# A change to a kernel

A Trainium2 kernel in raw Bass. Each change is traced through the code before it is run; then its result is given, and at the end why.

## The inputs

From the reference program:

~~~python
kernel_name = 'mk_seq_postln_d1_jaxref_r2_f7d420'
~~~

The reference program's inputs, by name, type and shape:

~~~text
L0_attn_x: float32 [16, 1024, 512]
L0_attn_Wqkv: float32 [1536, 512]
L0_attn_bqkv: float32 [1536]
L0_attn_gq: float32 [512]
L0_attn_gk: float32 [512]
L0_attn_Wout: float32 [512, 512]
L0_attn_bout: float32 [512]
L0_attn_gout: float32 [512]
L0_ffn_W_r: float32 [512, 512]
L0_ffn_W_k: float32 [512, 512]
L0_ffn_W_v: float32 [512, 512]
L0_ffn_mu_r: float32 [512]
L0_ffn_mu_k: float32 [512]
~~~

## The kernel

This version passes the check below. Parts that the changes do not touch are left out, as marked.

~~~python
from contextlib import ExitStack
import numpy as np
import concourse.bass as bass
from concourse import mybir
ALU = mybir.AluOpType
ACT = mybir.ActivationFunctionType
F32 = mybir.dt.float32
F32R = mybir.dt.float32r
P = 128
HEADS = 16
RMS_EPS = 1.1920929e-07
EPS_LIN = 1e-06
LN_EPS = 1e-05
def need(eng, sem, count):
    if not isinstance(count, int) or count > 0:
        eng.wait_ge(sem, count)
def f32(ap):
    return ap.bitcast(F32)
def postnorm_layer(nc, x, w_qkv, b_qkv, g_qk, w_out, b_out, g_out, w_r, w_k, w_v, mu_r, mu_k,
                   rope_cos, rope_sin, identity, out, y_mid):
    TOKENS, D = x.shape
    L = rope_cos.shape[0]
    KC = D // P
    DH = D // HEADS
    HF = DH // 2
    HC = P // DH
    NC = HEADS // HC
    EW = DH + 1
    TILES = TOKENS // P
    TB = L // P
    assert TB % 2 == 0 and TILES % TB == 0
    BT = 4
    BLK = BT * P
    BLOCKS = TOKENS // BLK
    BPB = L // BLK
    assert BPB == 2
    ctx = ExitStack()
    def sb(scope, name, shape, dt=F32):
        return scope.enter_context(nc.sbuf_tensor(name, shape, dt))
    def sem(name):
        return ctx.enter_context(nc.semaphore(name))
    with ctx:
        WR, WKF, WVF = range(3)
        wb_hi = sb(ctx, "wb_hi", [P, 3, KC, D], F32R)
        wb_lo = sb(ctx, "wb_lo", [P, 3, KC, D], F32R)
        ln_eps = sb(ctx, "ln_eps", [P, 1])
# ... lines 47 to 53 stand in the diff
        with ExitStack() as pa:
            WQ, WK, WV, WO = range(4)
            wa_hi = sb(pa, "wa_hi", [P, 4, KC, D], F32R)
            wa_lo = sb(pa, "wa_lo", [P, 4, KC, D], F32R)
            split = [(wa_hi[:, w], wa_lo[:, w]) for w in range(4)] + [(wb_hi[:, w], wb_lo[:, w]) for w in range(3)]
            rms_eps = sb(pa, "rms_eps", [P, 1])
# ... lines 60 to 63 left out
            psum_t = pa.enter_context(nc.psum_tensor("psum_t", [P, D], F32))
            psum_kv = pa.enter_context(nc.psum_tensor("psum_kv", [P, D], F32))
            psum_n = pa.enter_context(nc.psum_tensor("psum_n", [P, 2, D], F32))
            kv_cols = psum_kv[:, 0:NC * EW].rearrange("p (c e) -> p c e", e=EW)
            bias_qkv = sb(pa, "bias_qkv", [P, 3 * D])
            gain_qk = sb(pa, "gain_qk", [P, 2 * D])
            bias_o = sb(pa, "bias_o", [P, D])
            gain_o = sb(pa, "gain_o", [P, D])
            cos_t = sb(pa, "cos_t", [P, TB, HF])
# ... lines 73 to 79 stand in the diff
            k_raw = sb(pa, "k_raw", [P, D])
            v_raw = sb(pa, "v_raw", [P, D])
            q_g = sb(pa, "q_g", [P, D])
            k_g = sb(pa, "k_g", [P, D])
            q_cos = sb(pa, "q_cos", [P, D])
            q_sin = sb(pa, "q_sin", [P, D])
            k_cos = sb(pa, "k_cos", [P, D])
            k_sin = sb(pa, "k_sin", [P, D])
            q_ring = sb(pa, "q_ring", [P, TB, D])
            q_tile = sb(pa, "q_tile", [P, 2, D])
            k_rot = sb(pa, "k_rot", [P, D])
            k_feat = sb(pa, "k_feat", [P, D])
            v_ext = sb(pa, "v_ext", [P, HEADS, EW])
            squares = sb(pa, "squares", [P, D])
            sum_sq = sb(pa, "sum_sq", [P, 4])
            rms_qk = sb(pa, "rms_qk", [P, 2])
            inv_rms_k = sb(pa, "inv_rms_k", [P, 1])
            eps_q = sb(pa, "eps_q", [P, TB])
            qT_hi = sb(pa, "qT_hi", [P, NC, P], F32R)
            qT_lo = sb(pa, "qT_lo", [P, NC, P], F32R)
            kv_hi = sb(pa, "kv_hi", [P, NC, HC, EW], F32R)
            kv_lo = sb(pa, "kv_lo", [P, NC, HC, EW], F32R)
            den = sb(pa, "den", [P, 2, HEADS])
            attn = sb(pa, "attn", [P, D])
            aT_hi = sb(pa, "aT_hi", [P, KC, P], F32R)
            aT_lo = sb(pa, "aT_lo", [P, KC, P], F32R)
            o_raw = sb(pa, "o_raw", [P, D])
            o_norm = sb(pa, "o_norm", [P, D])
            h_sum = sb(pa, "h_sum", [P, D])
            inv_rms_o = sb(pa, "inv_rms_o", [P, 1])
            stats = sb(pa, "stats", [P, 6])
            mean_var = sb(pa, "mean_var", [P, 2])
# ... lines 112 to 120 stand in the diff
            t_x = sem("t_x")
            t_v = sem("t_v")
            t_a = sem("t_a")
            t_q = sem("t_q")
            t_o = sem("t_o")
# ... lines 126 to 128 left out
            t_n = sem("t_n")
            a_x = sem("a_x")
            a_v = sem("a_v")
            a_kf = sem("a_kf")
            a_a = sem("a_a")
            a_sq = sem("a_sq")
            a_qT = sem("a_qT")
            a_kv = sem("a_kv")
            a_so = sem("a_so")
            a_ro = sem("a_ro")
            a_sk = sem("a_sk")
            a_rms = sem("a_rms")
            a_std = sem("a_std")
            d_x = sem("d_x")
            d_v = sem("d_v")
            d_a = sem("d_a")
            d_q = sem("d_q")
            d_o = sem("d_o")
            d_qp = sem("d_qp")
            d_qT = sem("d_qT")
            d_kv = sem("d_kv")
# ... lines 150 to 152 left out
            d_de = sem("d_de")
            d_dr = sem("d_dr")
            d_at = sem("d_at")
            d_st = sem("d_st")
            d_mv = sem("d_mv")
            d_rk = sem("d_rk")
            d_is = sem("d_is")
            d_y = sem("d_y")
            d_kp = sem("d_kp")
            g_qg = sem("g_qg")
            g_qr = sem("g_qr")
            g_h = sem("g_h")
# ... lines 165 to 247 stand in the diff
                    for c in range(KC):
                        nc.tensor.matmul(psum, lhs_hi[:, c, :], wa_hi[:, w, c, :], start=(c == 0), stop=False)
                        nc.tensor.matmul(psum, lhs_hi[:, c, :], wa_lo[:, w, c, :], start=False, stop=False)
                        last = nc.tensor.matmul(psum, lhs_lo[:, c, :], wa_hi[:, w, c, :], start=False,
                                                stop=(c == KC - 1))
                    return last
                def transposed(src):
                    for c in range(KC):
# ... lines 256 to 303 stand in the diff
                            for g in range(HC):
                                h = c * HC + g
                                last = nc.tensor.matmul(
                                    kv_cols[g * DH:(g + 1) * DH, c, :], k_feat[:, h * DH:(h + 1) * DH],
                                    v_ext[:, h, :], start=(place == "second" and c == 0),
# ... lines 309 to 320 stand in the diff
                        need(pe, d_at, n - TB)
                        for c in range(NC):
                            dst = psum_n[:, c // 2, (c % 2) * HC * EW:(c % 2 + 1) * HC * EW]
                            khi = kv_hi[:, c].rearrange("p g e -> p (g e)")
                            klo = kv_lo[:, c].rearrange("p g e -> p (g e)")
                            nc.tensor.matmul(dst, qT_hi[:, c, :], khi, start=True, stop=False)
                            nc.tensor.matmul(dst, qT_hi[:, c, :], klo, start=False, stop=False)
                            last = nc.tensor.matmul(dst, qT_lo[:, c, :], khi, start=False, stop=True)
                        last.then_inc(t_n, 1)
# ... lines 330 to 379 stand in the diff
                                last = nc.scalar.activation(
# ... lines 381 to 390 stand in the diff
                        act.wait_ge(a_sk, n + 1)
# ... lines 392 to 452 stand in the diff
                        need(dve, g_h, n - TB - 1)
# ... lines 454 to 511 stand in the diff
                pool.memset(rms_eps[:, :], RMS_EPS)
                pool.memset(ln_eps[:, :], LN_EPS)
# ... lines 514 to 550 stand in the diff
            psum_u = pb.enter_context(nc.psum_tensor("psum_u", [P, 2, BLK], F32))
            psum_r = pb.enter_context(nc.psum_tensor("psum_r", [P, 2, D], F32))
            psum_w = pb.enter_context(nc.psum_tensor("psum_w", [P, 2, D], F32))
            y_in = sb(pb, "y_in", [P, 2, BT, D])
# ... lines 555 to 606 left out
            def _(sp):
# ... lines 608 to 610 left out
                def step(m, b, s, first):
                    more = not (isinstance(m, int) and m == BLOCKS)
                    done = not (isinstance(m, int) and m < 2)
                    y_rows = tokens(y_mid, m) if more else None
                    out_rows = tokens(out, m - 2) if done else None
                    used, before = (v if isinstance(v, int) else sp.snap(v) for v in (BT * m - BT, m - 1))
                    if more:
                        need(sp, g_z, used)
                        sp.dma_start(y_in[:, s], y_rows).then_inc(y_loaded[s], 16)
                    if done:
                        sp.wait_ge(d_zo, before)
                        sp.dma_start(out_rows, z_out[:, :, :]).then_inc(out_stored, 16)
                blocks(sp, step)
                sp.wait_ge(d_zo, BLOCKS)
                sp.dma_start(tokens(out, BLOCKS - 1), z_out[:, :, :]).then_inc(out_stored, 16)
                sp.wait_ge(out_stored, 16 * BLOCKS)
            @block.tensor
            def _(pe):
# ... lines 629 to 634 left out
                def step(m, b, s, first):
                    more = not (isinstance(m, int) and m == BLOCKS)
                    if more:
                        pe.wait_ge(y_loaded[s], 16 * b + 16)
                        for c in range(KC):
                            need(pe, a_y, KC * m + c - 1)
                            for t in range(BT):
                                last = nc.tensor.transpose(psum_y[:, c % 2, t * P:(t + 1) * P],
                                                           y_in[:, s, t, c * P:(c + 1) * P], ident[:, :])
                            last.then_inc(t_y, 1)
                    if not first:
                        pe.wait_ge(d_ul, KC * m)
                        for t in range(BT):
                            need(pe, d_z, BT * m - BT + t - 1)
                            tok = slice(t * P, (t + 1) * P)
                            product(psum_w[:, t % 2, :], lambda c: uT_hi[:, c, tok], lambda c: uT_lo[:, c, tok],
                                    lambda c: wb_hi[:, WVF, c, :], lambda c: wb_lo[:, WVF, c, :]).then_inc(t_w, 1)
                    if more:
                        pe.wait_ge(d_ml, 2 * KC * m + KC)
                        for o in range(KC):
                            need(pe, a_ru, KC * m + o - 1)
                            feat = slice(o * P, (o + 1) * P)
                            product(psum_u[:, o % 2, :], lambda c: wb_hi[:, WKF, c, feat],
                                    lambda c: wb_lo[:, WKF, c, feat], lambda c: xk_hi[:, c, :],
                                    lambda c: xk_lo[:, c, :]).then_inc(t_u, 1)
                        pe.wait_ge(d_ml, 2 * KC * m + 2 * KC)
                        for t in range(BT):
                            need(pe, a_g, BT * m + t - 1)
                            tok = slice(t * P, (t + 1) * P)
                            product(psum_r[:, t % 2, :], lambda c: xr_hi[:, c, tok], lambda c: xr_lo[:, c, tok],
                                    lambda c: wb_hi[:, WR, c, :], lambda c: wb_lo[:, WR, c, :]).then_inc(t_r, 1)
                blocks(pe, step)
            @block.scalar
            def _(act):
                def step(m, b, s, first):
                    more = not (isinstance(m, int) and m == BLOCKS)
                    if more:
                        need(act, d_m, 2 * KC * m - 2 * KC)
                        if s == 1:
                            act.wait_ge(a_y, KC * m)
                            nc.scalar.activation(yT[:, 1, :, 0], yT[:, 0, :, BLK], ACT.Copy).then_inc(a_c, 1)
# ... lines 676 to 679 left out
                        for i in range(2 * KC):
# ... lines 681 to 686 left out
                            nc.scalar.activation(hi[:, c, :], mix[:, i % 2, :], ACT.Copy).then_inc(a_mh, 1)
                        need(act, t_w, BT * m)
                        for o in range(KC):
# ... lines 690 to 694 left out
                            nc.scalar.activation(uT_hi[:, o, :], relu_u[:, o % 2, :], ACT.Square).then_inc(a_uh, 1)
# ... lines 696 to 706 left out
            def _(dve):
                dve.wait_ge(zero_set, 1)
                def step(m, b, s, first):
# ... lines 710 to 715 left out
                    for i in range(2 * KC):
                        c = i % KC
                        if more:
# ... lines 719 to 722 left out
                            nc.vector.scalar_tensor_tensor(
                                out=mix[:, i % 2, :], in0=diff[:, c, :], scalar=mu[:, 1 - i // KC, c:c + 1],
                                in1=yT[:, s, c, 0:BLK], op0=ALU.mult, op1=ALU.add).then_inc(d_m, 1)
# ... lines 726 to 737 left out
                    if not first:
                        for t in range(BT):
                            dve.wait_ge(g_z, BT * m - BT + t + 1)
                            nc.vector.bn_stats(z_stats[:, t, :], z[:, t, :]).then_inc(d_zs, 1)
# ... lines 742 to 766 left out
                def step(m, b, s, first):
                    more = not (isinstance(m, int) and m == BLOCKS)
                    if more:
                        need(pool, d_m, 2 * KC * m)
                        if s == 1:
                            pool.wait_ge(a_c, b + 1)
                        for c in range(KC):
                            pool.wait_ge(a_y, KC * m + c + 1)
                            nc.gpsimd.tensor_tensor(diff[:, c, :], yT[:, s, c, 1:BLK + 1], yT[:, s, c, 0:BLK],
                                                    ALU.subtract).then_inc(g_d, 1)
                    if not first:
                        for t in range(BT):
                            pool.wait_ge(d_z, BT * m - BT + t + 1)
                            nc.gpsimd.tensor_tensor(z[:, t, :], z[:, t, :], y_in[:, 1 - s, t, :], ALU.add) \
                                .then_inc(g_z, 1)
                    if more:
                        for o in range(KC):
                            pool.wait_ge(a_ru, KC * m + o + 1)
                            need(pool, d_ul, KC * m + o - 1)
                            nc.gpsimd.tensor_tensor(act_u[:, o % 2, :], relu_u[:, o % 2, :], relu_u[:, o % 2, :],
                                                    ALU.mult).then_inc(g_u, 1)
# ... lines 788 to 790 left out
def kernel(**inputs):
# ... lines 792 to 795 left out
    B, L, D = x.shape
    DH = D // HEADS
# ... lines 798 to 824 left out
    y_mid = nc.dram_tensor("y_mid", (B * L, D), F32, kind="Internal").ap()
# ... lines 826 to 828 left out
~~~

## The check

Each version is built for the chip and then run in the instruction-level simulator with its race detector on. The run must end, and the outputs must be finite and agree with the reference within bounds. A version can fail by a data race, a semaphore race, a deadlock, NaN or inf, wrong values, a read of memory that it has not written, or a refusal by the build. The simulator fills memory that was never written with NaN and refuses most reads of bytes that still belong to an earlier tile. The race detector takes semaphore waits and drains, with what follows from them, as order. Queue order serves between TensorE's matmuls and transposes, except in the row-tile case below; on another engine it does not order a compute instruction's write after an earlier compute instruction's read, whatever the distance. It also counts as data races, when nothing orders them, two engines on one PSUM bank and 32-partition quadrant, reads included; two matmuls from different row tiles of one tiling mode into one bank and quadrant; and two Pool instructions in which different Q7 cores both read or both write the same 16 partitions, the cores being counted from each operand's start partition. A wait on an engine's compute instruction covers its earlier compute instructions. Most reads of SBUF or PSUM bytes last written under another tensor's name are refused, padding included.

## Change 1, to the kernel above

~~~diff
--- before.py
+++ after.py
@@ -47,7 +47,8 @@
         ident = sb(ctx, "ident", [P, P])
         mu = sb(ctx, "mu", [P, 2, KC])
         w_pieces = [w_qkv[:, 0:D], w_qkv[:, D:2 * D], w_qkv[:, 2 * D:3 * D], w_out, w_r, w_k, w_v]
-        weight_in = [sem("weight_in0"), sem("weight_in1")]
+        weight_in = sem("weight_in")
+        ident_in = sem("ident_in")
         const_in = sem("const_in")
         weight_hi = sem("weight_hi")
         weight_done = sem("weight_done")
@@ -73,7 +74,7 @@
             sin_t = sb(pa, "sin_t", [P, TB, DH])
             ones = sb(pa, "ones", [P, HEADS])
             x_in = sb(pa, "x_in", [P, 2, D])
-            x_res = sb(pa, "x_res", [P, 2, D])
+            x_res = sb(pa, "x_res", [P, D])
             xT_hi = sb(pa, "xT_hi", [P, 2, KC, P], F32R)
             xT_lo = sb(pa, "xT_lo", [P, 2, KC, P], F32R)
             q_raw = sb(pa, "q_raw", [P, D])
@@ -112,9 +113,11 @@
             std_h = sb(pa, "std_h", [P, 1])
             inv_std = sb(pa, "inv_std", [P, 1])
             y_out = sb(pa, "y_out", [P, 2, D])
-            w_stage = q_ring[:, :, :].rearrange("p (s c) d -> p s c d", s=2)
+            stage = sb(pa, "stage", [P, KC, D])
+            w_stage = [q_ring[:, 0:KC, :], q_ring[:, KC:2 * KC, :]] + [stage[:, :, :]] * 5
+            CONSTS = 6
             x_loaded = [sem("x_loaded0"), sem("x_loaded1")]
-            res_loaded = [sem("res_loaded0"), sem("res_loaded1")]
+            res_loaded = sem("res_loaded")
             q_fetched = [sem("q_fetched0"), sem("q_fetched1")]
             y_stored = [sem("y_stored0"), sem("y_stored1")]
             consts_set = sem("consts_set")
@@ -165,83 +168,87 @@
             g_kg = sem("g_kg")
             g_kr = sem("g_kr")
             def steps(eng, step):
-                def head(pair, new, old, at_start=False):
+                half = TB // 2
+                def static(n):
+                    t = n % TB
+                    step(n, n // 2, n % 2, t, (t - 1) % TB, ("first", "second")[t] if t < 2 else "inner",
+                         lambda lag: 0 <= n - lag < TILES)
+                def head(batch):
                     for p, place in ((0, "first"), (1, "second")):
-                        step(2 * pair + p, pair, p, p, place, new, old, at_start)
-                def inner(pair0, new, old):
-                    with eng.Fori(1, TB // 2) as r:
+                        step(2 * half * batch + p, half * batch, p, p, (p - 1) % TB, place, lambda lag: True)
+                def inner(batch, has):
+                    with eng.Fori(1, half) as r:
                         for p in (0, 1):
-                            step((2 * pair0 + p) + 2 * r, pair0 + r, p, 2 * r + p, "inner", new, old, False)
-                half = TB // 2
-                head(0, True, False, True)
-                inner(0, True, False)
-                head(half, True, True, True)
-                inner(half, True, True)
+                            step((TB * batch + p) + 2 * r, half * batch + r, p, 2 * r + p, 2 * r + (p - 1),
+                                 "inner", has)
+                static(0)
+                static(1)
+                inner(0, lambda lag: lag < TB)
+                static(TB)
+                static(TB + 1)
+                inner(1, lambda lag: True)
                 with eng.Fori(2, TILES // TB) as batch:
-                    head(batch * half, True, True)
-                    inner(batch * half, True, True)
-                head(TILES // 2, False, True)
-                inner(TILES // 2, False, True)
-                step(TILES + TB, (TILES + TB) // 2, 0, 0, "end", False, False, False)
-            def lagging(place, new, old, at_start):
-                has_prev = (new and not (at_start and not old and place == "first")) or \
-                           (old and not new and place == "first")
-                has_done = (old and not (at_start and place == "first")) or place == "end"
-                return has_prev, has_done
+                    head(batch)
+                    inner(batch, lambda lag: True)
+                static(TILES)
+                static(TILES + 1)
+                inner(TILES // TB, lambda lag: lag >= TB)
+                static(TILES + TB)
+                static(TILES + TB + 1)
+            split_behind = {0: 2, 1: 3, TB: 4, TB + 1: 5, TILES: 6}
             block = pa.enter_context(nc.Block())
             @block.sync
             def _(sp):
-                for w in range(2):
-                    sp.dma_start(w_stage[:, w], w_pieces[w].rearrange("(c p) d -> p c d", p=P)) \
-                        .then_inc(weight_in[w], 16)
-                for dst, src in ((ident[:, :], identity), (mu[:, 0, :], mu_r.rearrange("(c p) -> p c", p=P)),
-                                 (mu[:, 1, :], mu_k.rearrange("(c p) -> p c", p=P)),
-                                 (bias_qkv[:, :], b_qkv.partition_broadcast(P)),
-                                 (gain_qk[:, :], g_qk.partition_broadcast(P)),
-                                 (bias_o[:, :], b_out.partition_broadcast(P)),
-                                 (gain_o[:, :], g_out.partition_broadcast(P)),
-                                 (cos_t[:, :, :], rope_cos.rearrange("(t p) f -> p t f", p=P)),
-                                 (sin_t[:, :, :], rope_sin.rearrange("(t p) f -> p t f", p=P))):
-                    sp.dma_start(dst, src, allow_slow_non_contiguous=True).then_inc(const_in, 16)
-                for w in range(2, 7):
-                    sp.wait_ge(weight_done, w - 1)
-                    sp.dma_start(w_stage[:, w % 2], w_pieces[w].rearrange("(c p) d -> p c d", p=P)) \
-                        .then_inc(weight_in[w % 2], 16)
+                def load_weight(w):
+                    sp.dma_start(w_stage[w], w_pieces[w].rearrange("(c p) d -> p c d", p=P)).then_inc(weight_in, 16)
+                sp.dma_start(ident[:, :], identity).then_inc(ident_in, 16)
+                load_weight(0)
+                consts = ((mu[:, 0, :], mu_r.rearrange("(c p) -> p c", p=P)),
+                          (mu[:, 1, :], mu_k.rearrange("(c p) -> p c", p=P)),
+                          (bias_qkv[:, :], b_qkv.partition_broadcast(P)),
+                          (gain_qk[:, :], g_qk.partition_broadcast(P)),
+                          (cos_t[:, :, :], rope_cos.rearrange("(t p) f -> p t f", p=P)),
+                          (sin_t[:, :, :], rope_sin.rearrange("(t p) f -> p t f", p=P)))
+                assert len(consts) == CONSTS
                 def ahead(count):
                     return count if isinstance(count, int) else sp.snap(count)
                 def rows(dram, first):
-                    return dram[bass.ds(first if isinstance(first, int) else sp.snap(first), P), :]
-                def step(n, pair, p, slot, place, new, old, at_start):
-                    has_prev, has_done = lagging(place, new, old, at_start)
-                    has_y = has_done and not (at_start and place == "second")
-                    x_rows = rows(x, n * P) if new else None
-                    ring_slot = slot if isinstance(slot, int) else sp.snap(slot)
-                    res_rows = rows(x, n * P - (TB + 1) * P) if has_done else None
-                    y_rows = rows(y_mid, n * P - (TB + 2) * P) if has_y else None
-                    m1, m7, m9, m10 = (ahead(n - 1), ahead(n - TB + 1), ahead(n - TB - 1), ahead(n - TB - 2))
-                    if new:
+                    return dram[bass.ds(ahead(first), P), :]
+                def step(n, pair, p, slot, before, place, has):
+                    x_rows = rows(x, n * P) if has(0) else None
+                    ring_slot = ahead(slot)
+                    res_rows = rows(x, n * P - (TB + 1) * P) if has(TB + 1) else None
+                    y_rows = rows(y_mid, n * P - (TB + 2) * P) if has(TB + 2) else None
+                    m1, m9 = ahead(n - 1), ahead(n - TB - 1)
+                    if has(0):
                         need(sp, t_x, m1)
                         sp.dma_start(x_in[:, p, :], x_rows).then_inc(x_loaded[p], 16)
-                    if old:
-                        if at_start:
+                    if isinstance(n, int) and n == 0:
+                        for dst, src in consts:
+                            sp.dma_start(dst, src, allow_slow_non_contiguous=True).then_inc(const_in, 16)
+                        load_weight(1)
+                        load_weight(2)
+                        sp.dma_start(bias_o[:, :], b_out.partition_broadcast(P)).then_inc(y_stored[0], 16)
+                        sp.dma_start(gain_o[:, :], g_out.partition_broadcast(P)).then_inc(y_stored[1], 16)
+                    if has(TB):
+                        if isinstance(n, int) and n <= TB + 1:
                             sp.wait_ge(g_qr, n - TB + 1)
                         else:
                             sp.wait_ge(t_qT, m9)
                         sp.dma_start(q_tile[:, p, :], q_ring[:, ring_slot, :]).then_inc(q_fetched[p], 16)
-                    if has_done:
-                        need(sp, g_h, m10)
-                        sp.dma_start(x_res[:, 1 - p, :], res_rows) \
-                            .then_inc(res_loaded[1 - p], 16)
-                    if has_y:
+                    if has(TB + 1):
+                        need(sp, g_h, m9)
+                        sp.dma_start(x_res[:, :], res_rows).then_inc(res_loaded, 16)
+                    if has(TB + 2):
                         sp.wait_ge(d_y, m9)
-                        sp.dma_start(y_rows, y_out[:, p, :]) \
-                            .then_inc(y_stored[p], 16)
+                        sp.dma_start(y_rows, y_out[:, p, :]).then_inc(y_stored[p], 16)
+                    if isinstance(n, int) and n in split_behind and split_behind[n] < len(w_pieces) - 1:
+                        w = split_behind[n] + 1
+                        sp.wait_ge(weight_done, w)
+                        load_weight(w)
                 steps(sp, step)
-                sp.wait_ge(d_y, TILES)
-                sp.dma_start(y_mid[(TILES - 1) * P:TILES * P, :], y_out[:, (TILES - 1) % 2, :]) \
-                    .then_inc(y_stored[(TILES - 1) % 2], 16)
                 for p in (0, 1):
-                    sp.wait_ge(y_stored[p], 16 * (TILES // 2))
+                    sp.wait_ge(y_stored[p], 16 * (TILES // 2) + 16)
             @block.tensor
             def _(pe):
                 def product(psum, lhs_hi, lhs_lo, w):
@@ -256,48 +263,48 @@
                         last = nc.tensor.transpose(psum_t[:, c * P:(c + 1) * P], src[:, c * P:(c + 1) * P],
                                                    ident[:, :])
                     return last
-                pe.wait_ge(const_in, 16 * 9)
-                def step(n, pair, p, slot, place, new, old, at_start):
-                    has_prev, has_done = lagging(place, new, old, at_start)
-                    if new:
+                def weight_ready(n, at, w):
+                    if isinstance(n, int) and n == at:
+                        pe.wait_ge(weight_done, w + 1)
+                pe.wait_ge(ident_in, 16)
+                def step(n, pair, p, slot, before, place, has):
+                    if has(0):
                         pe.wait_ge(x_loaded[p], 16 * pair + 16)
-                        if old:
-                            need(pe, d_qT, n - TB)
+                        if has(TB + 1):
+                            pe.wait_ge(d_qT, n - TB)
                         else:
                             need(pe, d_x, n)
                         transposed(x_in[:, p, :]).then_inc(t_x, 1)
-                    if has_prev:
+                    if has(1):
                         need(pe, d_v, n - 1)
-                        if at_start and n == 1:
-                            pe.wait_ge(weight_done, WV + 1)
+                        weight_ready(n, 1, WV)
                         product(psum_v[:, :], xT_hi[:, 1 - p], xT_lo[:, 1 - p], WV).then_inc(t_v, 1)
-                    if has_done:
+                    if has(TB + 1):
                         pe.wait_ge(d_at, n - TB)
-                        if new:
+                        if has(0):
                             pe.wait_ge(d_x, n + 1)
                         else:
                             pe.wait_ge(d_qT, n - TB)
                         transposed(attn[:, :]).then_inc(t_a, 1)
-                    if new:
+                    if has(0):
                         pe.wait_ge(d_x, n + 1)
                         need(pe, d_q, n)
-                        if at_start and n == 0:
-                            pe.wait_ge(weight_done, WQ + 1)
+                        weight_ready(n, 0, WQ)
                         product(psum_q[:, :], xT_hi[:, p], xT_lo[:, p], WQ).then_inc(t_q, 1)
-                    if has_done:
+                    if has(TB + 1):
                         pe.wait_ge(d_a, n - TB)
                         need(pe, d_o, n - TB - 1)
+                        weight_ready(n, TB + 1, WO)
                         product(psum_o[:, :], aT_hi, aT_lo, WO).then_inc(t_o, 1)
-                    if old:
+                    if has(TB):
                         pe.wait_ge(q_fetched[p], 16 * pair - 16 * (TB // 2) + 16)
-                        if has_done:
+                        if has(TB + 1):
                             pe.wait_ge(d_a, n - TB)
                         else:
                             pe.wait_ge(d_x, n + 1)
                         transposed(q_tile[:, p, :]).then_inc(t_qT, 1)
-                    if has_prev:
+                    if has(1):
                         pe.wait_ge(a_kf, n)
-                        pe.wait_ge(a_v, n)
                         if place == "second":
                             need(pe, d_kv, n - 1)
                         for c in range(NC):
@@ -309,12 +316,11 @@
                                     stop=(place == "first"), skip_group_check=True,
                                     tile_position=(0, g * DH))
                         last.then_inc(t_kv, 1)
-                    if new:
+                    if has(0):
                         need(pe, d_k, n)
-                        if at_start and n == 0:
-                            pe.wait_ge(weight_done, WK + 1)
+                        weight_ready(n, 0, WK)
                         product(psum_k[:, :], xT_hi[:, p], xT_lo[:, p], WK).then_inc(t_k, 1)
-                    if old:
+                    if has(TB):
                         pe.wait_ge(d_qT, n - TB + 1)
                         if place == "first":
                             pe.wait_ge(d_kv, n)
@@ -330,50 +336,47 @@
                 steps(pe, step)
             @block.scalar
             def _(act):
-                for w in range(7):
-                    act.wait_ge(weight_in[w % 2], 16 * (w // 2) + 16)
-                    nc.scalar.activation(split[w][0], w_stage[:, w % 2], ACT.Copy).then_inc(weight_hi, 1)
-                act.wait_ge(consts_set, 1)
-                def step(n, pair, p, slot, place, new, old, at_start):
-                    has_prev, has_done = lagging(place, new, old, at_start)
-                    if new:
+                def weight_high(w):
+                    act.wait_ge(weight_in, 16 * (w + 1))
+                    nc.scalar.activation(split[w][0], w_stage[w], ACT.Copy).then_inc(weight_hi, 1)
+                def chunks(psum):
+                    return psum[:, :].rearrange("p (c t) -> p c t", t=P)
+                weight_high(0)
+                def step(n, pair, p, slot, before, place, has):
+                    if has(0):
                         act.wait_ge(t_x, n + 1)
                         need(act, t_v, n - 1)
-                        nc.scalar.activation(xT_hi[:, p], psum_t[:, :].rearrange("p (c t) -> p c t", c=KC),
-                                             ACT.Copy).then_inc(a_x, 1)
-                    if has_prev:
-                        act.wait_ge(g_kr, n)
+                        nc.scalar.activation(xT_hi[:, p], chunks(psum_t), ACT.Copy).then_inc(a_x, 1)
+                    if isinstance(n, int) and n == 0:
+                        weight_high(1)
+                        act.wait_ge(consts_set, 1)
+                    if has(TB + 1):
+                        act.wait_ge(t_a, n - TB)
+                        need(act, t_o, n - TB - 1)
+                        nc.scalar.activation(aT_hi[:, :, :], chunks(psum_t), ACT.Copy).then_inc(a_a, 1)
+                    if has(1):
+                        act.wait_ge(d_rk, n)
                         need(act, t_kv, n - 1)
-                        nc.scalar.activation(k_feat[:, :], k_rot[:, :], ACT.Relu).then_inc(a_kf, 1)
-                        act.wait_ge(d_rk, n)
                         nc.scalar.activation(v_ext[:, :, DH], ones[:, :], ACT.Copy, scale=inv_rms_k[:, :])
                         act.wait_ge(d_v, n)
                         nc.scalar.activation(v_ext[:, :, 0:DH], v_raw[:, :].rearrange("p (h d) -> p h d", d=DH),
                                              ACT.Copy, scale=inv_rms_k[:, :]).then_inc(a_v, 1)
-                    if has_done:
-                        act.wait_ge(t_a, n - TB)
-                        need(act, t_o, n - TB - 1)
-                        nc.scalar.activation(aT_hi[:, :, :], psum_t[:, :].rearrange("p (c t) -> p c t", c=KC),
-                                             ACT.Copy).then_inc(a_a, 1)
-                    if new:
+                        act.wait_ge(g_kr, n)
+                        nc.scalar.activation(k_feat[:, :], k_rot[:, :], ACT.Relu).then_inc(a_kf, 1)
+                    if has(TB + 2):
+                        act.wait_ge(d_mv, n - TB - 1)
+                        need(act, d_is, n - TB - 2)
+                        nc.scalar.activation(std_h[:, :], mean_var[:, 1:2], ACT.Sqrt, bias=ln_eps[:, :]) \
+                            .then_inc(a_std, 1)
+                    if has(0):
                         act.wait_ge(d_q, n + 1)
                         need(act, a_rms, n)
                         nc.scalar.activation(squares[:, :], q_raw[:, :], ACT.Square,
                                              accum_out=sum_sq[:, 0:1]).then_inc(a_sq, 1)
-                    if has_done:
-                        act.wait_ge(d_o, n - TB)
-                        if new:
-                            act.wait_ge(a_sq, n + 1)
-                        nc.scalar.activation(squares[:, :], o_raw[:, :], ACT.Square,
-                                             accum_out=sum_sq[:, 2:3]).then_inc(a_so, 1)
-                        act.wait_ge(a_so, n - TB)
-                        nc.scalar.activation(sum_sq[:, 3:4], sum_sq[:, 2:3], ACT.Sqrt, bias=rms_eps[:, :],
-                                             scale=1.0 / D).then_inc(a_ro, 1)
-                    if old:
+                    if has(TB):
                         act.wait_ge(t_qT, n - TB + 1)
                         need(act, t_n, n - TB)
-                        nc.scalar.activation(qT_hi[:, :, :], psum_t[:, :].rearrange("p (c t) -> p c t", c=NC),
-                                             ACT.Relu).then_inc(a_qT, 1)
+                        nc.scalar.activation(qT_hi[:, :, :], chunks(psum_t), ACT.Relu).then_inc(a_qT, 1)
                         if place == "first":
                             act.wait_ge(t_kv, n)
                             for g in range(HC):
@@ -381,10 +384,19 @@
                                     kv_hi[g * DH:(g + 1) * DH, :, g, :], kv_cols[g * DH:(g + 1) * DH, :, :],
                                     ACT.Copy)
                             last.then_inc(a_kv, TB)
-                    if new:
+                    if has(TB + 1):
+                        act.wait_ge(d_o, n - TB)
+                        if has(0):
+                            act.wait_ge(a_sq, n + 1)
+                        nc.scalar.activation(squares[:, :], o_raw[:, :], ACT.Square,
+                                             accum_out=sum_sq[:, 2:3]).then_inc(a_so, 1)
+                        act.wait_ge(a_so, n - TB)
+                        nc.scalar.activation(sum_sq[:, 3:4], sum_sq[:, 2:3], ACT.Sqrt, bias=rms_eps[:, :],
+                                             scale=1.0 / D).then_inc(a_ro, 1)
+                    if has(0):
                         act.wait_ge(d_k, n + 1)
                         act.wait_ge(a_sq, n + 1)
-                        if has_done:
+                        if has(TB + 1):
                             act.wait_ge(a_so, n - TB)
                         nc.scalar.activation(squares[:, :], k_raw[:, :], ACT.Square,
                                              accum_out=sum_sq[:, 1:2]).then_inc(a_sk, 1)
@@ -392,61 +404,111 @@
                         need(act, d_rk, n)
                         nc.scalar.activation(rms_qk[:, :], sum_sq[:, 0:2], ACT.Sqrt, bias=rms_eps[:, :],
                                              scale=1.0 / D).then_inc(a_rms, 1)
-                    if has_done:
-                        act.wait_ge(d_mv, n - TB)
-                        need(act, d_is, n - TB - 1)
-                        nc.scalar.activation(std_h[:, :], mean_var[:, 1:2], ACT.Sqrt, bias=ln_eps[:, :]) \
-                            .then_inc(a_std, 1)
+                    if isinstance(n, int) and n in split_behind:
+                        weight_high(split_behind[n])
                 steps(act, step)
             @block.vector
             def _(dve):
-                for w in range(7):
+                def weight_low(w):
                     dve.wait_ge(weight_hi, w + 1)
-                    nc.vector.tensor_tensor(split[w][1], w_stage[:, w % 2], f32(split[w][0]), ALU.subtract) \
+                    nc.vector.tensor_tensor(split[w][1], w_stage[w], f32(split[w][0]), ALU.subtract) \
                         .then_inc(weight_done, 1)
-                dve.wait_ge(const_in, 16 * 9)
-                dve.wait_ge(consts_set, 1)
-                def rotate(dst_cos, dst_sin, src, slot):
-                    nc.vector.tensor_tensor(
-                        dst_cos[:, :].rearrange("p (g f) -> p g f", f=HF), src[:, :].rearrange("p (g f) -> p g f", f=HF),
+                def chunks(psum):
+                    return psum[:, :].rearrange("p (c t) -> p c t", t=P)
+                def times_cos(dst, src, slot):
+                    return nc.vector.tensor_tensor(
+                        dst[:, :].rearrange("p (g f) -> p g f", f=HF), src[:, :].rearrange("p (g f) -> p g f", f=HF),
                         cos_t[:, slot, :].unsqueeze(1).to_broadcast([P, D // HF, HF]), ALU.mult)
+                def times_sin(dst, src, slot):
                     return nc.vector.tensor_tensor(
-                        dst_sin[:, :].rearrange("p (g f) -> p g f", f=DH), src[:, :].rearrange("p (g f) -> p g f", f=DH),
+                        dst[:, :].rearrange("p (g f) -> p g f", f=DH), src[:, :].rearrange("p (g f) -> p g f", f=DH),
                         sin_t[:, slot, :].unsqueeze(1).to_broadcast([P, D // DH, DH]), ALU.mult)
-                def step(n, pair, p, slot, place, new, old, at_start):
-                    has_prev, has_done = lagging(place, new, old, at_start)
-                    if new:
+                weight_low(0)
+                def step(n, pair, p, slot, before, place, has):
+                    if has(TB + 1):
+                        dve.wait_ge(t_n, n - TB)
+                        nums = psum_n[:, :, 0:2 * HC * EW].rearrange("p b (h e) -> p b h e", e=EW)
+                        den_v = den[:, :, :].rearrange("p s (b h) -> p s b h", b=2)
+                        nc.vector.tensor_scalar(den_v[:, 0], nums[:, :, :, DH], eps_q[:, bass.ds(before, 1)], None,
+                                                ALU.add).then_inc(d_de, 1)
+                        dve.wait_ge(d_de, n - TB)
+                        nc.vector.reciprocal(den[:, 1, :], den[:, 0, :]).then_inc(d_dr, 1)
+                        dve.wait_ge(d_dr, n - TB)
+                        need(dve, t_a, n - TB - 1)
+                        for b in (0, 1):
+                            last = nc.vector.tensor_tensor(
+                                attn[:, b * D // 2:(b + 1) * D // 2].rearrange("p (h d) -> p h d", d=DH),
+                                nums[:, b, :, 0:DH], den_v[:, 1, b].unsqueeze(2).to_broadcast([P, HEADS // 2, DH]),
+                                ALU.mult)
+                        last.then_inc(d_at, 1)
+                    if has(0):
                         dve.wait_ge(a_x, n + 1)
-                        nc.vector.tensor_tensor(xT_lo[:, p], psum_t[:, :].rearrange("p (c t) -> p c t", c=KC),
-                                                f32(xT_hi[:, p]), ALU.subtract).then_inc(d_x, 1)
-                    if has_prev:
+                        nc.vector.tensor_tensor(xT_lo[:, p], chunks(psum_t), f32(xT_hi[:, p]), ALU.subtract) \
+                            .then_inc(d_x, 1)
+                    if isinstance(n, int) and n == 0:
+                        weight_low(1)
+                        dve.wait_ge(const_in, 16 * CONSTS)
+                        dve.wait_ge(consts_set, 1)
+                        for s in (0, 1):
+                            dve.wait_ge(y_stored[s], 16)
+                    if has(1):
+                        dve.wait_ge(a_rms, n)
+                        need(dve, a_v, n - 1)
+                        nc.vector.tensor_scalar(eps_q[:, bass.ds(before, 1)], rms_qk[:, 0:1], EPS_LIN, None, ALU.mult)
+                        nc.vector.reciprocal(inv_rms_k[:, :], rms_qk[:, 1:2]).then_inc(d_rk, 1)
+                        dve.wait_ge(g_kg, n)
+                        need(dve, g_kr, n - 1)
+                        times_cos(k_cos, k_g, before)
+                        times_sin(k_sin, k_g, before).then_inc(d_kp, 1)
                         dve.wait_ge(t_v, n)
-                        need(dve, a_v, n - 1)
                         nc.vector.tensor_tensor(v_raw[:, :], psum_v[:, :], bias_qkv[:, 2 * D:3 * D], ALU.add) \
                             .then_inc(d_v, 1)
-                    if has_done:
+                    if has(TB + 1):
                         dve.wait_ge(a_a, n - TB)
-                        nc.vector.tensor_tensor(aT_lo[:, :, :], psum_t[:, :].rearrange("p (c t) -> p c t", c=KC),
-                                                f32(aT_hi[:, :, :]), ALU.subtract).then_inc(d_a, 1)
-                    if new:
+                        nc.vector.tensor_tensor(aT_lo[:, :, :], chunks(psum_t), f32(aT_hi[:, :, :]), ALU.subtract) \
+                            .then_inc(d_a, 1)
+                    if has(TB + 2):
+                        dve.wait_ge(g_h, n - TB - 1)
+                        nc.vector.bn_stats(stats[:, :], h_sum[:, :]).then_inc(d_st, 1)
+                        dve.wait_ge(consts_set, 1)
+                        dve.wait_ge(d_st, n - TB - 1)
+                        nc.vector.bn_aggr(mean_var[:, :], stats[:, :]).then_inc(d_mv, 1)
+                    if has(0):
                         dve.wait_ge(t_q, n + 1)
                         need(dve, a_sq, n)
                         need(dve, g_qg, n)
                         nc.vector.tensor_tensor(q_raw[:, :], psum_q[:, :], bias_qkv[:, 0:D], ALU.add) \
                             .then_inc(d_q, 1)
+                    if has(TB + 2):
+                        dve.wait_ge(a_std, n - TB - 1)
+                        nc.vector.reciprocal(inv_std[:, :], std_h[:, :]).then_inc(d_is, 1)
+                        dve.wait_ge(d_is, n - TB - 1)
+                        dve.wait_ge(y_stored[p], 16 * pair - 16 * (TB // 2))
+                        nc.vector.tensor_scalar(y_out[:, p, :], h_sum[:, :], mean_var[:, 0:1], inv_std[:, :],
+                                                ALU.subtract, ALU.mult).then_inc(d_y, 1)
+                    if has(0):
                         dve.wait_ge(g_qg, n + 1)
                         need(dve, g_qr, n)
-                        rotate(q_cos, q_sin, q_g, slot).then_inc(d_qp, 1)
-                    if has_done:
+                        times_cos(q_cos, q_g, slot)
+                    if has(TB + 1):
                         dve.wait_ge(t_o, n - TB)
                         need(dve, a_so, n - TB - 1)
                         nc.vector.tensor_tensor(o_raw[:, :], psum_o[:, :], bias_o[:, :], ALU.add).then_inc(d_o, 1)
-                    if old:
+                    if has(0):
+                        times_sin(q_sin, q_g, slot).then_inc(d_qp, 1)
+                    if has(TB):
                         dve.wait_ge(a_qT, n - TB + 1)
                         nc.vector.scalar_tensor_tensor(
-                            out=qT_lo[:, :, :], in0=psum_t[:, :].rearrange("p (c t) -> p c t", c=NC), scalar=0.0,
+                            out=qT_lo[:, :, :], in0=chunks(psum_t), scalar=0.0,
                             in1=f32(qT_hi[:, :, :]), op0=ALU.max, op1=ALU.subtract).then_inc(d_qT, 1)
-                    if has_done:
+                        if place == "first":
+                            dve.wait_ge(a_kv, n)
+                            for g in range(HC):
+                                last = nc.vector.tensor_tensor(
+                                    kv_lo[g * DH:(g + 1) * DH, :, g, :], kv_cols[g * DH:(g + 1) * DH, :, :],
+                                    f32(kv_hi[g * DH:(g + 1) * DH, :, g, :]), ALU.subtract)
+                            last.then_inc(d_kv, TB)
+                    if has(TB + 1):
                         dve.wait_ge(a_ro, n - TB)
                         nc.vector.reciprocal(inv_rms_o[:, :], sum_sq[:, 3:4]).then_inc(d_ro, 1)
                         dve.wait_ge(d_ro, n - TB)
@@ -454,58 +516,14 @@
                         nc.vector.scalar_tensor_tensor(out=o_norm[:, :], in0=o_raw[:, :], scalar=inv_rms_o[:, :],
                                                        in1=gain_o[:, :], op0=ALU.mult, op1=ALU.mult) \
                             .then_inc(d_on, 1)
-                    if old and place == "first":
-                        dve.wait_ge(a_kv, n)
-                        for g in range(HC):
-                            last = nc.vector.tensor_tensor(
-                                kv_lo[g * DH:(g + 1) * DH, :, g, :], kv_cols[g * DH:(g + 1) * DH, :, :],
-                                f32(kv_hi[g * DH:(g + 1) * DH, :, g, :]), ALU.subtract)
-                        last.then_inc(d_kv, TB)
-                    if new:
+                    if has(0):
                         dve.wait_ge(t_k, n + 1)
                         need(dve, a_sk, n)
                         need(dve, g_kg, n)
                         nc.vector.tensor_tensor(k_raw[:, :], psum_k[:, :], bias_qkv[:, D:2 * D], ALU.add) \
                             .then_inc(d_k, 1)
-                    if has_done:
-                        dve.wait_ge(g_h, n - TB)
-                        nc.vector.bn_stats(stats[:, :], h_sum[:, :]).then_inc(d_st, 1)
-                        dve.wait_ge(consts_set, 1)
-                        dve.wait_ge(d_st, n - TB)
-                        nc.vector.bn_aggr(mean_var[:, :], stats[:, :]).then_inc(d_mv, 1)
-                    if old:
-                        dve.wait_ge(t_n, n - TB + 1)
-                        nums = psum_n[:, :, 0:2 * HC * EW].rearrange("p b (h e) -> p b h e", e=EW)
-                        den_v = den[:, :, :].rearrange("p s (b h) -> p s b h", b=2)
-                        nc.vector.tensor_scalar(den_v[:, 0], nums[:, :, :, DH], eps_q[:, bass.ds(slot, 1)], None,
-                                                ALU.add).then_inc(d_de, 1)
-                        dve.wait_ge(d_de, n - TB + 1)
-                        nc.vector.reciprocal(den[:, 1, :], den[:, 0, :]).then_inc(d_dr, 1)
-                        dve.wait_ge(d_dr, n - TB + 1)
-                        if has_done:
-                            dve.wait_ge(t_a, n - TB)
-                        for b in (0, 1):
-                            last = nc.vector.tensor_tensor(
-                                attn[:, b * D // 2:(b + 1) * D // 2].rearrange("p (h d) -> p h d", d=DH),
-                                nums[:, b, :, 0:DH], den_v[:, 1, b].unsqueeze(2).to_broadcast([P, HEADS // 2, DH]),
-                                ALU.mult)
-                        last.then_inc(d_at, 1)
-                    if new:
-                        dve.wait_ge(a_rms, n + 1)
-                        need(dve, a_v, n)
-                        nc.vector.tensor_scalar(eps_q[:, bass.ds(slot, 1)], rms_qk[:, 0:1], EPS_LIN, None, ALU.mult)
-                        nc.vector.reciprocal(inv_rms_k[:, :], rms_qk[:, 1:2]).then_inc(d_rk, 1)
-                        dve.wait_ge(g_kg, n + 1)
-                        need(dve, g_kr, n)
-                        rotate(k_cos, k_sin, k_g, slot).then_inc(d_kp, 1)
-                    if has_done:
-                        dve.wait_ge(a_std, n - TB)
-                        nc.vector.reciprocal(inv_std[:, :], std_h[:, :]).then_inc(d_is, 1)
-                        dve.wait_ge(d_is, n - TB)
-                        if not at_start:
-                            dve.wait_ge(y_stored[1 - p], 16 * pair - 16 * (TB // 2 + 1 - p))
-                        nc.vector.tensor_scalar(y_out[:, 1 - p, :], h_sum[:, :], mean_var[:, 0:1], inv_std[:, :],
-                                                ALU.subtract, ALU.mult).then_inc(d_y, 1)
+                    if isinstance(n, int) and n in split_behind:
+                        weight_low(split_behind[n])
                 steps(dve, step)
             @block.gpsimd
             def _(pool):
@@ -514,37 +532,36 @@
                 pool.memset(ones[:, :], 1.0)
                 pool.memset(kv_hi[:, :, :, :].bitcast(F32), 0.0)
                 pool.memset(kv_lo[:, :, :, :].bitcast(F32), 0.0).then_inc(consts_set, 1)
-                pool.wait_ge(const_in, 16 * 9)
-                pool.wait_ge(weight_done, 7)
+                pool.wait_ge(const_in, 16 * CONSTS)
+                pool.wait_ge(weight_done, 2)
                 def add_parts(dst, cos_part, sin_part):
                     halves = [t.rearrange("p (h s f) -> p h s f", s=2, f=HF) for t in (dst, cos_part, sin_part)]
                     for s in (0, 1):
                         last = nc.gpsimd.tensor_tensor(halves[0][:, :, s], halves[1][:, :, s],
                                                        halves[2][:, :, 1 - s], ALU.add)
                     return last
-                def step(n, pair, p, slot, place, new, old, at_start):
-                    has_prev, has_done = lagging(place, new, old, at_start)
-                    if new:
+                def step(n, pair, p, slot, before, place, has):
+                    if has(1):
+                        pool.wait_ge(d_kp, n)
+                        need(pool, a_kf, n - 1)
+                        add_parts(k_rot[:, :], k_cos[:, :], k_sin[:, :]).then_inc(g_kr, 1)
+                    if has(0):
                         pool.wait_ge(d_q, n + 1)
                         need(pool, d_qp, n)
                         nc.gpsimd.tensor_tensor(q_g[:, :], q_raw[:, :], gain_qk[:, 0:D], ALU.mult).then_inc(g_qg, 1)
                         pool.wait_ge(d_qp, n + 1)
-                        if old:
+                        if has(TB):
                             pool.wait_ge(q_fetched[p], 16 * pair - 16 * (TB // 2) + 16)
                         add_parts(q_ring[:, slot, :], q_cos[:, :], q_sin[:, :]).then_inc(g_qr, 1)
-                    if has_done:
+                    if has(TB + 1):
                         pool.wait_ge(d_on, n - TB)
-                        pool.wait_ge(res_loaded[1 - p], 16 * pair - 16 * (TB // 2 - p))
+                        pool.wait_ge(res_loaded, 16 * n - 16 * TB)
                         need(pool, d_y, n - TB - 1)
-                        nc.gpsimd.tensor_tensor(h_sum[:, :], o_norm[:, :], x_res[:, 1 - p, :], ALU.add) \
-                            .then_inc(g_h, 1)
-                    if new:
+                        nc.gpsimd.tensor_tensor(h_sum[:, :], o_norm[:, :], x_res[:, :], ALU.add).then_inc(g_h, 1)
+                    if has(0):
                         pool.wait_ge(d_k, n + 1)
                         need(pool, d_kp, n)
                         nc.gpsimd.tensor_tensor(k_g[:, :], k_raw[:, :], gain_qk[:, D:2 * D], ALU.mult).then_inc(g_kg, 1)
-                        pool.wait_ge(d_kp, n + 1)
-                        need(pool, a_kf, n)
-                        add_parts(k_rot[:, :], k_cos[:, :], k_sin[:, :]).then_inc(g_kr, 1)
                 steps(pool, step)
         with ExitStack() as pb:
             psum_y = pb.enter_context(nc.psum_tensor("psum_y", [P, 2, BLK], F32))
~~~

### Trace

1. The hunks, in order:
- Two `weight_in` semaphores become one; `ident_in` is new.
- `x_res` shrinks to one slot.
- `w_stage` becomes two halves of `q_ring` plus a new `stage`; `res_loaded` becomes single.
- `steps` passes `before` and `has(lag)`. Statistics and y_out lag 10, attn division lags 9, K rotation lags 1.
- SP interleaves weight loads; bias_o and gain_o arrive on `y_stored`.
- PE gates weights by `weight_ready` and drops the `a_v` wait.
- ACT and DVE split weights 2..6 at steps 0, 1, TB, TB+1 and TILES, and reorder their work.
- Pool starts after `weight_done` 2 and moves k_rot to the step's front.

2. Shapes. `psum_n` and `nums` need NC = 4, so D = 512, DH = 32, KC = 4. `BPB == 2` gives L = 1024, TB = 8. Both weight halves fill `q_ring` exactly. Space in bytes: wb 49152, wa 65536, biases and gains 14336, tables and ones 1600, x_in, x_res, xT 14336, nine raw/rotation tiles 18432, q_ring 16384, q_tile 4096, k_rot and k_feat 4096, v_ext 2112, squares 2048, qT 4096, kv 4224, den 128, attn 2048, aT 4096, o_raw, o_norm, h_sum 6144, y_out 4096, stage 8192, ident and mu 544, small ones about 110. The sum is about 225800, under 229376 by 3.5 KB. The earlier kernel's sum, 219656, already exceeded 208 KiB and built, so that reserve is not in force in full; its exact size is not printed. No refusal follows from these figures.

3. Loop bounds. static(0), static(1): only lags 0 and 1 as they exist. inner(0): n = 2..7. n = 8: lag 8. n = 9: lag 9 too. n = 10..15: all. Tail: TILES has lags 1, 8, 9, 10; TILES+1..TILES+7 have 8, 9, 10; TILES+8 has 9 and 10; TILES+9 has 10. Each count ends at TILES. `before` is (n-1)%8, also the slot of tile n-9.

4. Does psum_t keep one user at a time? At n = 10, x transposes wait `d_qT` 2, attn waits `d_x` 11, q waits `d_a` 2. At n = 8, `need(pe, d_x, n)` covers step 7's x readers. In the tail, attn waits `d_qT, n - TB`, which reaches TILES at TILES+8. The single use is preserved.

5. `eps_q[before]` is read for tile n-9 and then rewritten for tile n-1 on DVE. Is that WAR ordered? `dve.wait_ge(d_de, n - TB)` lies between them and covers the reader. `den[:, 1]` is rewritten after `t_n` n-8, which PE raised behind its `d_at` wait for the previous division. Both close.

6. PE lost `a_v`. It waits `a_kf, n`; ACT issues the v_ext writes before k_feat, and a wait on a later ACT instruction covers them. k_feat and v_ext are overwritten after `t_kv` n-1. ACT's wait for `g_kr` n needs pool's add, which needs `d_kp` n; DVE gets there from `g_kg` n (previous step). No cycle appears.

7. LayerNorm chain at n = 10: DVE waits `g_h` 1, makes stats, then `d_mv` 1; ACT makes `a_std` 1; DVE waits it and writes y_out[0] after `y_stored[0]` 16. At n = 12 the wait is 32, so the first store has landed. mean_var and inv_std are rewritten only after `g_h` n-9, which pool raised behind `d_y` n-10. The bias and gain DMAs on `y_stored` are waited by DVE at step 0, and stores follow `d_y`, so their increments are ordered. The final wait, 16*(TILES/2)+16, agrees with the count.

8. Single x_res: at n = 9 the load needs nothing and pool waits 16. At n = 10 SP waits `g_h` 1 before the load, pool waits 32. Each next load follows the consumer of the previous one, hence one DMA in flight on `res_loaded`. Ordered.

9. Stage reuse: load 3 waits `weight_done` 3, after DVE's split 2 at step 0; load 4 waits 4, after split 3 at step 1; load 5 waits 5 at n = 8; load 6 waits 6 at n = 9. Split 6 runs at TILES. SP's waits target DVE work of the same step, whose inputs SP has issued already. PE uses WV at step 1 behind 3 and WO at step 9 behind 4. Pool writes q_ring after `weight_done` 2, clear of pieces 0 and 1. No overwrite or deadlock.

10. Now the merged `weight_in`. SP issues `load_weight(0)`, then in step 0 the x load (`need(sp, t_x, -1)` emits nothing), the constants, `load_weight(1)` and `load_weight(2)`. No wait stands among these. All three add 16 to `weight_in`:
`sp.dma_start(w_stage[w], ...).then_inc(weight_in, 16)`.
ACT's first split is `act.wait_ge(weight_in, 16 * (w + 1))` with w = 0, a wait for 16 while up to 48 are on the way. Can increments of loads 1 and 2 meet it?

11. The Trainium skill's DMA page states that completion is not FIFO per issuing engine, that a DMA's 16 increments come from engines finishing independently, and that two DMAs in flight sharing one semaphore can pass a wait before the first has fully landed. Here 15 increments of load 0 plus one of load 1 make 16 while one engine's partitions of piece 0 are outstanding. The same holds for 32 in `weight_high(1)` with load 2 in flight. Nothing ACT does precedes the issue of load 1: SP needs no signal from it. The earlier version put pieces 0 and 1 on separate semaphores and reused one only after `weight_done`. The suspicion stands.

12. By contrast, `const_in` is waited only at its full 96, and `weight_in` 48 is the full sum of the issued loads; loads 3..6 each start behind `weight_done`. The fault is confined to waits 16 and 32.

13. Forecast: the reordered pipeline holds in every count followed. The first meeting is ACT's wait for 16 on `weight_in`, which different DMAs' increments can meet. That is a semaphore race in the opening instructions, with a dependent unordered read of `q_ring` behind it; the semaphore class ranks first.

Verdict before the run: it fails with a semaphore race (chance of passing: 6 in 100).

### Result

The version failed with a semaphore race.

~~~text
SemaphoreRace: Activation (I-1832) waits for semaphore $100 weight_in >= 16, which can be met by SP (I-53) (incremented it to 16) and also by SP (I-62) (incremented it to 48): on hardware the wait may pass after either.
~~~

## Trying a fix

Steps 10 and 11 found it: Activation I-1832 waits for weight_in >= 16 while SP I-53 (to 16) and I-62 (to 48, likely piece 2's load) are both unordered with it. Separate counts for pieces 0, 1 and the stage slot keep the early loads.

~~~diff
--- before.py
+++ after.py
@@ -48,5 +48,5 @@
         mu = sb(ctx, "mu", [P, 2, KC])
         w_pieces = [w_qkv[:, 0:D], w_qkv[:, D:2 * D], w_qkv[:, 2 * D:3 * D], w_out, w_r, w_k, w_v]
-        weight_in = sem("weight_in")
+        weight_in = [sem("weight_in0"), sem("weight_in1"), sem("weight_in2")]
         ident_in = sem("ident_in")
         const_in = sem("const_in")
@@ -201,5 +201,6 @@
             def _(sp):
                 def load_weight(w):
-                    sp.dma_start(w_stage[w], w_pieces[w].rearrange("(c p) d -> p c d", p=P)).then_inc(weight_in, 16)
+                    sp.dma_start(w_stage[w], w_pieces[w].rearrange("(c p) d -> p c d", p=P)) \
+                        .then_inc(weight_in[min(w, 2)], 16)
                 sp.dma_start(ident[:, :], identity).then_inc(ident_in, 16)
                 load_weight(0)
@@ -338,5 +339,5 @@
             def _(act):
                 def weight_high(w):
-                    act.wait_ge(weight_in, 16 * (w + 1))
+                    act.wait_ge(weight_in[min(w, 2)], 16 * max(w - 1, 1))
                     nc.scalar.activation(split[w][0], w_stage[w], ACT.Copy).then_inc(weight_hi, 1)
                 def chunks(psum):
~~~

Pieces 0 and 1 each get a semaphore with a single load. Pieces 2 to 6 share the third, with waits of 16 to 80; each later load follows weight_done and so the previous ACT wait. Two more semaphores are the only added resource. The remaining risk is a second fault in the reordered pipeline that this early stop hid, though the counts followed there agree. Chance of passing: 85 in 100.

The patched version passed the check.

The patched version passes, so the fault is gone and no further one showed in the simulator; it was not run on a chip. The patch cures the race and adds no wait. It gives up the merging into one semaphore, and keeps the early loads. Of the two named, I-53's increment is the one that the wait is meant to count, and I-62 is the stray one. Its count of 48 makes it the load of piece 2, and the load of piece 1, issued between the two, is stray in the same way.

## Why change 1 failed

An increment that a wait did not count is safe if it is ordered after the wait or after the increments counted; I-62's is neither. That increments of two DMAs in flight can together meet one wait rests on the message and on the Trainium skill's DMA page. Before the change, each slot's semaphore and `weight_done` supplied that order. A chip would be exposed too: ACT could split partly stale bytes of `q_ring`, and the low part that DVE forms would rest on that wrong high part (not run).

The trace in hindsight. The forecast was right. Steps 10 and 11 decided it: no wait stands among the three loads, and increments of different loads can add up to 16. Step 2's items add to 225806, which agrees with its "about 225800". The pass of the patched version settles the doubt about space.

To carry over. When a change merges per-buffer DMA semaphores into one with rising thresholds, list the DMAs that can be in flight at each wait; each increment that a wait does not count must be ordered after the wait or after the increments that it counts, or it can help to meet the threshold early.
